# A change to a kernel

A Trainium2 kernel in Tile. Each change is traced through the code before it is run; then its result is given, and at the end why.

## The inputs

The reference program's inputs, by name, type and shape:

~~~text
x: float32 [128, 32, 256]
ctx_1024: float32 [128, 257, 256]
L0_xattn_Wq: float32 [256, 256]
L0_xattn_bq: float32 [256]
L0_xattn_Wk: float32 [256, 256]
L0_xattn_bk: float32 [256]
L0_xattn_Wv: float32 [256, 256]
L0_xattn_bv: float32 [256]
L0_attn_Wq: float32 [128, 256]
L0_attn_bq: float32 [128]
L0_attn_Wk: float32 [128, 256]
L0_attn_bk: float32 [128]
L0_attn_Wv: float32 [128, 256]
L0_attn_bv: float32 [128]
L0_attn_Wo: float32 [256, 128]
L0_attn_bo: float32 [256]
L0_ffn_w1: float32 [1024, 256]
L0_ffn_w2: float32 [256, 1024]
L1_xattn_wq: float32 [16, 16, 16]
L1_xattn_bq: float32 [16, 16]
L1_xattn_wk: float32 [16, 16, 16]
L1_xattn_bk: float32 [16, 16]
L1_xattn_wv: float32 [16, 16, 16]
L1_xattn_bv: float32 [16, 16]
L1_xattn_wo: float32 [256, 256]
L1_xattn_bo: float32 [256]
L1_attn_Wq: float32 [256, 256]
L1_attn_bq: float32 [256]
L1_attn_Wk: float32 [256, 256]
L1_attn_bk: float32 [256]
L1_attn_Wv: float32 [256, 256]
L1_attn_bv: float32 [256]
L1_ffn_router_w: float32 [8, 256]
L1_ffn_w1: float32 [8, 256, 1024]
L1_ffn_w2: float32 [8, 1024, 256]
~~~

## The kernel

This version passes the check below. Parts that the changes do not touch are left out, as marked.

~~~python
from contextlib import ExitStack
import concourse.bass as bass
import concourse.tile as tile
from concourse import mybir
from concourse._compat import with_exitstack
from concourse.masks import make_identity
F32 = mybir.dt.float32
BF16 = mybir.dt.bfloat16
I32 = mybir.dt.int32
AF = mybir.ActivationFunctionType
ALU = mybir.AluOpType
AX = mybir.AxisListType
PSUM = bass.MemoryType.PSUM
DRAM = bass.MemoryType.DRAM
P = 128
D = 256
# ... lines 17 to 24 stand in the diff
MAX_RB = 4
TS = 128
IDW = 16
MASKED = -1e30
MAGIC = 12582912.0
EPS = 1e-5
# ... lines 31 to 34 left out
def routed_together(G):
    few = [2, 1, 1]
    left = max(0, G - sum(few))
    return [MAX_RB] * (left // MAX_RB) + [1] * (left % MAX_RB + G - left - sum(few) * (G > sum(few))) + few * (G > sum(few))
def rounds_of_tiles(together):
    per, most, pairs = [], 0, 0
    for n in together:
        pairs += 2 * n * P
        full = max(0, pairs // TS - E + 1)
        per.append(full - most)
# ... lines 45 to 47 left out
class Slots:
    def __init__(self, items):
        self.free = [(0.0, i, t) for i, t in enumerate(items)]
        self.waiting = []
class Thread:
    def __init__(self, work, rank, at):
        self.work, self.rank, self.at = work, rank, at
# ... lines 55 to 57 left out
class Order:
    LAG = {"PE": 150.0, "DVE": 70.0, "ACT": 70.0, "POOL": 90.0, "SP": 3500.0}
# ... lines 60 to 62 left out
    def __init__(self):
# ... lines 64 to 66 left out
        self.now = None
    def thread(self, work, rank, at=None):
        t = Thread(work, rank, self.now.at if at is None else at)
        outer, self.now = self.now, t
        self.go_on(t, None)
        self.now = outer
        return t
    def give(self, slots, item):
        at = self.now.at
        if slots.waiting:
            t = min(slots.waiting, key=lambda t: t.rank)
            slots.waiting.remove(t)
            t.at = max(t.at, at)
            outer, self.now = self.now, t
            self.go_on(t, item)
            self.now = outer
        else:
            slots.free.append((at, len(slots.free), item))
    def go_on(self, t, value):
        while True:
            try:
                ask = t.work.send(value)
            except StopIteration:
                t.done = t.at
                for w in t.waiting:
                    w.at = max(w.at, t.at)
                    outer, self.now = self.now, w
                    self.go_on(w, None)
                    self.now = outer
                return
            value = None
            if isinstance(ask, Slots):
                if not ask.free:
                    ask.waiting.append(t)
# ... lines 101 to 105 left out
            elif isinstance(ask, float):
                t.at += ask
            elif isinstance(ask, Thread):
                if ask.done is None:
                    ask.waiting.append(t)
                    return
                t.at = max(t.at, ask.done)
            else:
                t.ask = ask
                self.ready.append(t)
                return
    def run(self):
        while self.ready:
            best = None
            for t in self.ready:
                for choice in t.ask:
                    begin = max(t.at, self.until[choice[0]])
# ... lines 123 to 126 left out
                    key = (begin, t.rank, begin + ns)
# ... lines 128 to 131 left out
            if len(t.ask) > 1:
                ends = [max(t.at, self.until[c[0]]) + c[1] + self.SPARE.get(c[0], 0.0) for c in t.ask]
# ... lines 134 to 138 left out
            begin = max(t.at, self.until[choice[0]])
            choice[2]()
            self.until[choice[0]] = begin + ns
            t.at = begin + ns + (choice[4] if len(choice) > 4 else self.LAG[choice[0]])
            t.ask = None
            outer, self.now = self.now, t
            self.go_on(t, None)
            self.now = outer
        self.span = max(self.until.values())
@with_exitstack
def perceiver(ctx: ExitStack, tc: tile.TileContext, a: dict, out: bass.AP):
    nc = tc.nc
    n_tok = a["x"].shape[0]
    G = n_tok // P
    TOGETHER = routed_together(G)
    CAP = capacity(n_tok)
    REG = region(n_tok)
    ROUNDS = rounds_of_tiles(TOGETHER)
# ... lines 157 to 160 left out
    const = ctx.enter_context(tc.tile_pool(name="const", bufs=1))
    dram = ctx.enter_context(tc.tile_pool(name="dram", bufs=1, space=DRAM))
    small = ctx.enter_context(tc.tile_pool(name="small", bufs=6))
    x_rows = dram.tile([n_tok + P, D], F32, name="x_rows")
    slot_ids = dram.tile([n_slots, IDW], I32, name="slot_ids")
    def cload(name, shape, dtype=F32, eng=None):
        t = const.tile(shape, dtype, name=name)
        (eng or nc.sync).dma_start(t, a[name])
        return t
    cols = cload("cols", [P, 14])
    rows = const.tile([P, 3, D], F32, name="rows")
    nc.sync.dma_start(rows, a["rows"][0:3].partition_broadcast(P))
    wv0 = cload("wv0", [P, 2, D])
    wqa = cload("wqa", [P, 2, P])
    wka = cload("wka", [P, 2, P])
# ... lines 176 to 181 stand in the diff
    nc.scalar.dma_start(bv0, a["rows"][3].partition_broadcast(P))
    nc.vector.tensor_scalar_mul(bv0, bv0, 1.0 / 16)
    ident = const.tile([P, P], F32, name="ident")
    make_identity(nc, ident)
    identb = const.tile([P, P], BF16, name="identb")
    nc.vector.tensor_copy(identb, ident)
# ... lines 188 to 191 left out
    def keep_where(t, pattern, base, mult, fill, op=ALU.is_ge):
        nc.gpsimd.affine_select(
            out=t, in_=t, pattern=pattern, compare_op=op, fill=fill, base=base, channel_multiplier=mult
        )
    def blocks(t, size, fill):
        keep_where(t, [[-S, NB], [0, size]], 0, 1, fill)
        keep_where(t, [[S, NB], [0, size]], S - 1, -1, fill)
    causal = const.tile([P, P], F32, name="causal")
    nc.gpsimd.memset(causal, 0.0)
    blocks(causal, S, MASKED)
# ... lines 202 to 204 left out
    blocks(band, S, MASKED)
# ... lines 206 to 211 left out
    own4 = const.tile([P, 4], F32, name="own4")
    nc.vector.tensor_tensor(own4, own8[:, 0:4], own8[:, 4:8], ALU.add)
    same_q = const.tile([P, S], F32, name="same_q")
    nc.gpsimd.memset(same_q, 0.0)
    for h in range(4):
        keep_where(same_q, [[-1, S]], -S * h, 1, 1.0, ALU.not_equal)
    own_b = const.tile([P, NB], F32, name="own_b")
    nc.gpsimd.memset(own_b, 1.0)
    keep_where(own_b, [[-S, NB]], 0, 1, 0.0)
    keep_where(own_b, [[S, NB]], S - 1, -1, 0.0)
    own2 = const.tile([P, 2], F32, name="own2")
    nc.vector.tensor_tensor(own2, own4[:, 0:2], own4[:, 2:4], ALU.add)
    to_own = const.tile([P, 2, 2, 2, 2, 16], F32, name="to_own")
    nc.gpsimd.memset(to_own, 0.0)
    for c in range(2):
        for i in range(2):
            for h in range(2):
                lo = (2 * c + h) * S
                nc.gpsimd.memset(to_own[lo : lo + S, i, c, i, h, :], 1.0)
    before = const.tile([P, P], F32, name="before")
# ... lines 232 to 241 left out
    logits = const.tile([P, G, E], F32, name="logits")
# ... lines 243 to 262 left out
    with tc.tile_pool(name="prep", bufs=1) as prep, tc.tile_pool(name="ps_p", bufs=3, space=PSUM) as ps_m:
# ... lines 264 to 271 left out
        for wq, wk, n, fold, fold_b, fold_c, scale in (
            ("wq0", "wk0", 0, fold0, fold0_b, fold0_c, 1.0), ("wql", "wkl", 8, foldl, foldl_b, foldl_c, 1.0 / 16),
        ):
            wq, wk = pload(wq, [P, 2, D]), pload(wk, [P, 2, D])
            bq, bk = cols[:, n : n + 2], cols[:, n + 2 : n + 4]
            for jc in range(2):
# ... lines 278 to 282 left out
                nc.vector.tensor_scalar_mul(fold[:, jc, :], fps, scale)
# ... lines 284 to 296 left out
            nc.vector.tensor_scalar_mul(fold_b, cps[:, 0:2], scale)
            if n == 0:
                nc.vector.tensor_copy(fold0_u, cps[:, 2:4])
            else:
                nc.vector.tensor_scalar_mul(wvl[:, :, D], cps[:, 2:4], scale)
            nc.vector.tensor_scalar_mul(fold_c, cps[:, 4:5], scale)
# ... lines 303 to 305 left out
        for c in range(2):
# ... lines 307 to 315 left out
            nc.vector.tensor_scalar(fold1_b[:, c, :], own2, b1, None, ALU.mult)
# ... lines 317 to 326 left out
        for n, (name, shape, wq) in enumerate((("w1", [P, 2, FF], w1q), ("w2", [P, 8, D], w2q))):
# ... lines 328 to 330 left out
            part = small.tile([P, 1], F32, name="part")
            nc.vector.tensor_reduce(part, wf, AX.X, ALU.add, apply_absolute_value=True)
            tot = ps_m.tile([P, 1], F32, name="tot", tag="m")
            nc.tensor.matmul(tot, lhsT=ones, rhs=part, start=True, stop=True)
            s = wscale[:, n : n + 1]
            nc.vector.tensor_scalar(s, tot, 1.0 / (FF * D), EPS, ALU.mult, ALU.max)
            inv = small.tile([P, 1], F32, name="inv")
            nc.vector.reciprocal(inv, s)
            nc.vector.tensor_scalar(wf, wf, inv, -1.0, ALU.mult, ALU.max)
            nc.vector.tensor_scalar(wf, wf, 1.0, MAGIC, ALU.min, ALU.add)
            nc.vector.tensor_scalar(wqf, wf, MAGIC, None, ALU.subtract)
            nc.vector.tensor_scalar_mul(s, s, 1.0 / 127.0)
# ... lines 343 to 356 stand in the diff
    rows_mid = Slots(
        [(keep.tile([P, 2, TS], F32, name=f"xTm{i}"), keep.tile([P, 8, TS], F32, name=f"hT{i}")) for i in range(2)]
    )
# ... lines 360 to 368 stand in the diff
            self.parts = [self.all[:, i * size : (i + 1) * size] for i in range(of)]
            self.back = 0
    def side_by_side(name, n, of, size, view):
        got = []
        for i in range(0, n, of):
            g = Parts(name, i, min(of, n - i), size)
            got += [(view(t), g) for t in g.parts]
# ... lines 376 to 382 stand in the diff
        got = yield slots
        to_take[id(slots)] -= 1
        if to_take[id(slots)] == 0:
            while slots.free:
                late(slots, slots.free.pop()[2])
# ... lines 388 to 398 left out
    whole = Slots([None])
    ffn = Slots(
        [
            (
                keep.tile([P, FF], F32, name=f"h{i}"), keep.tile([P, 2, P], BF16, name=f"xqT{i}"),
                keep.tile([P, 8, P], BF16, name=f"hqT{i}"),
# ... lines 405 to 408 left out
    class Lane:
        part = {
            "qx": ("wide", 0, 2 * D), "qT": ("wide", 0, D), "sm": ("wide", D, P), "pTa": ("wide", D + P, P),
# ... lines 412 to 415 left out
        def __call__(self, name, *shape):
            if name in self.part:
                of, lo, n = self.part[name]
                t = self(of, 2 * D)[:, lo : lo + n]
                return t if len(shape) == 1 else t.rearrange(self.dims[len(shape)], **dict(zip("abcd", shape)))
            if name not in self.made:
# ... lines 422 to 429 stand in the diff
        return [("DVE", ns, emit)]
    def act(ns, emit, table=None):
        return [("ACT", ns, emit, table)] if table else [("ACT", ns, emit)]
    def pool(ns, emit):
        return [("POOL", ns, emit)]
    def copy(out, in_, n):
        return [
            ("ACT", 160 + 0.82 * n, lambda: nc.scalar.copy(out, in_)),
            ("DVE", 160 + 1.03 * n, lambda: nc.vector.tensor_copy(out, in_)),
        ]
    def less_magic(out, in_, n):
        return [
            ("ACT", 160 + 0.86 * n, lambda: nc.scalar.activation(out, in_, AF.Copy, bias=-MAGIC)),
            ("DVE", 160 + 1.03 * n, lambda: nc.vector.tensor_scalar(out, in_, MAGIC, None, ALU.subtract)),
        ]
    def load_context(b, got):
        kT = yield from taken_from(keysT)
        yield [("SP", 1000, lambda: nc.sync.dma_start(kT[0], a["ctxT"][b]))]
        kn = yield from taken_from(keys)
        yield [("SP", 1000, lambda: nc.sync.dma_start(kn[0], a["ctx"][b]))]
        got.append((kT, kn))
    def layernorm(ln, xg):
        st, mv, rstd, xn = ln("st", 6), ln("mv", 2), ln("rstd", 1), ln("xn", D)
# ... lines 453 to 460 left out
        yield dve(415, lambda: nc.vector.tensor_scalar(xn, xg, mv[:, 0:1], rstd, ALU.subtract, ALU.mult))
        return xn
    def transposed(ln, x, name):
        t = ln(name, 2, P)
        ps = yield ps_g
        pt = ps[:, 0:D].rearrange("p (c t) -> p c t", c=2)
        def turn():
            for c in range(2):
                nc.tensor.transpose(pt[:, c, :], x[:, c * P : (c + 1) * P], ident)
        yield pe(250, turn)
        yield copy(t, pt, D)
        order.give(ps_g, ps)
        return t
    def over_tokens(col, n):
        return col.unsqueeze(2).to_broadcast([P, n, P])
    def plus_row(xg, row):
        yield dve(330, lambda: nc.vector.tensor_tensor(xg, xg, row, ALU.add))
    def products(out, pairs):
        for n, (lhsT, rhs) in enumerate(pairs):
            nc.tensor.matmul(out, lhsT=lhsT, rhs=rhs, start=n == 0, stop=n == len(pairs) - 1)
    def folded_queries(xnT, ps, w):
        for oc in range(2):
            products(
# ... lines 484 to 497 stand in the diff
        xn = yield from layernorm(ln, xg)
        xb = order.thread(plus_row(xg, bv0), rank)
        xnT = yield from transposed(ln, xn, "xnT")
        qT, qb, nm, sums, ri = ln("qT", 2, P), ln("qb", 1), ln("nm", 1), ln("sums", 1), ln("ri", 1)
        ps = yield ps_g
        cps = ps[:, 256:257]
        def queries():
            folded_queries(xnT, ps, fold0)
            products(cps, [(xnT[:, kc, :], fold0_u[:, kc : kc + 1]) for kc in range(2)])
# ... lines 507 to 513 left out
        yield dve(160, lambda: nc.vector.tensor_tensor(qb, cps, fold0_c, ALU.add))
        order.give(ps_g, ps)
        yield loaded
        sps = yield ps_g
        def scores():
            for c in range(2):
                for b in range(NB):
                    nc.tensor.matmul(
                        sps[b * S : (b + 1) * S, 0:SK], lhsT=qT[:, c, b * S : (b + 1) * S], rhs=kv[b][0][0][:, c, :],
# ... lines 523 to 529 stand in the diff
            nc.vector.tensor_scalar(nm, nm, qb, qb, ALU.subtract, ALU.add)
        yield dve(690, top)
        e = yield probs
# ... lines 533 to 561 stand in the diff
        yield pe(860, lambda: products(ops[:, 0:D], [(aT[:, dc, :], wv0[:, dc, :]) for dc in range(2)]))
        yield xb
        def finish():
            nc.vector.reciprocal(ri, sums)
            nc.vector.tensor_scalar_mul(ri, ri, 1.0 / 16)
            nc.vector.scalar_tensor_tensor(xg, ops[:, 0:D], ri, xg, ALU.mult, ALU.add)
        yield dve(800, finish)
        order.give(ps_g, ops)
    def masked_softmax(ln, sps, mask, scale, qb=None):
        sm, mx, nm, sums, ri = ln("sm", P), ln("mx", 1), ln("nm", 1), ln("sums", 1), ln("ri", 1)
        def top():
            nc.vector.tensor_tensor_reduce(
                out=sm, in0=sps[:, 0:P], in1=mask, scale=1.0, scalar=-3.0e38, op0=ALU.add, op1=ALU.max, accum_out=mx
            )
            if qb is None:
                nc.vector.tensor_scalar_mul(nm, mx, -scale)
            else:
                nc.vector.tensor_scalar(mx, mx, qb, None, ALU.add)
                nc.vector.scalar_tensor_tensor(nm, mx, -scale, qb, ALU.mult, ALU.add)
        yield dve(520 if qb is None else 680, top)
        order.give(ps_g, sps)
        yield act(
            590, lambda: nc.scalar.activation(sm, sm, AF.Exp, bias=nm, scale=scale, accum_out=sums), "exp"
        )
        ps = yield ps_g
        pT = ln("pTa", P)
        yield pe(125, lambda: nc.tensor.transpose(ps[:, 0:P], sm, ident))
        yield copy(pT, ps[:, 0:P], P)
        order.give(ps_g, ps)
        return pT, ri, lambda: nc.vector.reciprocal(ri, sums)
    def self_attention_0(g, ln, rank):
        xg = ln.x
        xn = yield from layernorm(ln, xg)
        xb = order.thread(plus_row(xg, rows[:, 1, :]), rank)
        xnT = yield from transposed(ln, xn, "xnT")
        qkT, v, oT = ln("qT", 2, P), ln("xn", D), ln("oT", P)
        ps = yield ps_g
        qkp = ps[:, 0:D].rearrange("p (c t) -> p c t", c=2)
        vps = ps[:, D : D + P]
        def project():
            for n, w in enumerate((wqa, wka)):
                products(qkp[:, n, :], [(w[:, kc, :], xnT[:, kc, :]) for kc in range(2)])
            products(vps, [(xnT[:, kc, :], wva[:, kc, :]) for kc in range(2)])
# ... lines 605 to 608 left out
        sps = yield ps_g
        yield pe(215, lambda: products(sps[:, 0:P], [(qkT[:, 0, :], qkT[:, 1, :])]))
        pT, ri, invert = yield from masked_softmax(ln, sps, causal, 128.0**-0.5)
        ops = yield ps_g
        yield pe(215, lambda: products(ops[:, 0:P], [(v[:, 0:P], pT)]))
        yield copy(oT, ops[:, 0:P], P)
        order.give(ps_g, ops)
        yps = yield ps_g
        yield pe(430, lambda: products(yps[:, 0:D], [(oT, woa)]))
        yield xb
        def finish():
            invert()
            nc.vector.scalar_tensor_tensor(xg, yps[:, 0:D], ri, xg, ALU.mult, ALU.add)
        yield dve(650, finish)
        order.give(ps_g, yps)
    def rounded(ln, v, n):
        am, sc, worth = ln("am", 1), ln("sc", 1), ln(f"worth{n}", 1)
        def scale():
            nc.vector.tensor_reduce(am, v, AX.X, ALU.max, apply_absolute_value=True)
            nc.vector.tensor_scalar(worth, am, EPS, wscale[:, n : n + 1], ALU.max, ALU.mult)
            nc.vector.tensor_scalar(am, am, EPS, 1.0 / 127.0, ALU.max, ALU.mult)
            nc.vector.reciprocal(sc, am)
        yield dve(640 + v.shape[1], scale)
        yield dve(200 + 0.53 * v.shape[1], lambda: nc.vector.tensor_scalar(v, v, sc, MAGIC, ALU.mult, ALU.add))
        return worth
    def feed_forward_0(g, ln):
        xg = ln.x
        xn = yield from layernorm(ln, xg)
        worth = yield from rounded(ln, xn, 0)
        buf = yield ffn
        h, xqT, hqT = buf
        ps = yield ps_g
        pt = ps[:, 0:D].rearrange("p (c t) -> p c t", c=2)
        def turn():
            for c in range(2):
                nc.tensor.transpose(pt[:, c, :], xn[:, c * P : (c + 1) * P], ident)
        yield pe(250, turn)
        yield less_magic(xqT, pt, D)
        order.give(ps_g, ps)
        def half(f):
            hps = yield ps_g
            yield pe(
                440, lambda: products(hps, [(xqT[:, kc, :], w1q[:, kc, f * 512 : (f + 1) * 512]) for kc in range(2)])
            )
            yield act(
                690, lambda: nc.scalar.activation(h[:, f * 512 : (f + 1) * 512], hps, AF.Gelu, scale=worth), "gelu"
            )
            order.give(ps_g, hps)
        other = order.thread(half(1), order.now.rank)
        yield from half(0)
        yield other
        worth = yield from rounded(ln, h, 1)
        def quarter(n):
            ps = yield ps_g
            pt = ps.rearrange("p (c t) -> p c t", c=4)
            def turn():
                for c in range(4):
                    nc.tensor.transpose(pt[:, c, :], h[:, (4 * n + c) * P : (4 * n + c + 1) * P], ident)
            yield pe(500, turn)
            yield less_magic(hqT[:, 4 * n : 4 * n + 4, :], pt, 512)
            order.give(ps_g, ps)
        other = order.thread(quarter(1), order.now.rank)
# ... lines 671 to 673 left out
        yield pe(900, lambda: products(yps[:, 0:D], [(hqT[:, fc, :], w2q[:, fc, :]) for fc in range(8)]))
        order.give(ffn, buf)
        yield dve(485, lambda: nc.vector.scalar_tensor_tensor(xg, yps[:, 0:D], worth, xg, ALU.mult, ALU.add))
        order.give(ps_g, yps)
    def cross_attention_1(g, ln, rank, loaded, kv):
        xg = ln.x
# ... lines 680 to 686 stand in the diff
            for c in range(2):
                products(ps[:, c * P : (c + 1) * P], [(fold1[:, c, :], xnT[:, c, :])])
                products(cps[:, 8 * c : 8 * c + 8], [(xnT[:, c, :], fold1_u[:, c, :])])
        yield pe(900, queries)
        yield dve(175, lambda: nc.vector.tensor_tensor(qb_tok, cps, fold1_c, ALU.add))
        spread = ln("spread", 4, NB, 4)
        def moved():
            yield dve(
                200,
                lambda: nc.vector.tensor_tensor(
                    spread, qb_tok.rearrange("p (ch r) -> p ch r", ch=4).unsqueeze(2).to_broadcast([P, 4, NB, 4]),
                    own_b.unsqueeze(1).unsqueeze(3).to_broadcast([P, 4, NB, 4]), ALU.mult,
                ),
            )
            out = ps[:, 288:304]
            def move():
                for ch in range(4):
                    nc.tensor.matmul(
                        out[ch * S : (ch + 1) * S], lhsT=same_q, rhs=spread[:, ch].rearrange("p b r -> p (b r)"),
# ... lines 706 to 712 stand in the diff
                out_q, in_q = qx[:, c, :, h, :], ps[:, c * P : (c + 1) * P].rearrange("p (b q) -> p b q", b=NB)
                m, b = own2[:, h : h + 1], fold1_b[:, c, h : h + 1]
                yield [
# ... lines 716 to 725 stand in the diff
            kT, kn = kv[b][0]
            sps = yield ps_s
            def scores():
# ... lines 729 to 747 stand in the diff
                    yield t
                if hf["avp"] is None:
                    def taken():
                        hf["avp"] = yield ps_g
                    if not hf["asked"]:
                        hf["asked"].append(order.thread(taken(), order.now.rank))
                    yield hf["asked"][0]
# ... lines 755 to 788 stand in the diff
            order.give(probs, e)
            for _, av in both:
                yield av
            give_back(keys, kn)
        def half(n):
            hf = halves[n]
            for t in [order.thread(batch(b, hf), (rank[0], 1 + b)) for b in (2 * n, 2 * n + 1)]:
                yield t
            avp = hf["avp"].rearrange("p (sb n) -> p sb n", sb=4)
            own = aT[:, n].rearrange("p s (b q) -> p (s b) q", b=2)
            for k in range(4):
                part = avp[:, :, k * S : (k + 1) * S]
                if k == 0:
                    yield dve(350, lambda: nc.vector.tensor_scalar(own, part, own4[:, 0:1], None, ALU.mult))
                else:
                    yield dve(
                        350,
                        lambda: nc.vector.scalar_tensor_tensor(own, part, own4[:, k : k + 1], own, ALU.mult, ALU.add),
                    )
            order.give(ps_g, hf["avp"])
        second = []
        first = order.thread(half(0), (rank[0], 1))
# ... lines 811 to 835 stand in the diff
            lambda: nc.vector.tensor_tensor(
# ... lines 837 to 843 stand in the diff
        yield dve(425, lambda: nc.vector.tensor_tensor(xg, ops[:, 0:D], xg, ALU.add))
        order.give(ps_g, ops)
    def self_attention_1(g, ln):
        xg = ln.x
        xn = yield from layernorm(ln, xg)
        xnT = yield from transposed(ln, xn, "xnT")
        qT, v, qb = ln("qT", 2, P), ln("xn", D), ln("qb", 1)
        ps = yield ps_g
        yield pe(860, lambda: folded_queries(xnT, ps, foldl))
# ... lines 853 to 859 left out
        sps = yield ps_g
        yield pe(430, lambda: products(sps[:, 0:P], [(qT[:, oc, :], xnT[:, oc, :]) for oc in range(2)]))
        vps = yield ps_g
        yield pe(870, lambda: products(vps[:, 0 : D + 1], [(xnT[:, kc, :], wvl[:, kc, :]) for kc in range(2)]))
        def values():
            nc.vector.tensor_tensor(qb, vps[:, D : D + 1], foldl_c, ALU.add)
# ... lines 866 to 868 left out
        pT, ri, invert = yield from masked_softmax(ln, sps, band, 1.0, qb)
        ops = yield ps_g
        yield pe(430, lambda: products(ops[:, 0:D], [(pT, v)]))
        def finish():
            invert()
            nc.vector.scalar_tensor_tensor(xg, ops[:, 0:D], ri, xg, ALU.mult, ALU.add)
        yield dve(650, finish)
        order.give(ps_g, ops)
    def router(g, ln):
        xg = ln.x
        sent = [order.thread(locked(at_out, "POOL", 1000, lambda: nc.gpsimd.dma_start(out[g * P : (g + 1) * P, :], xg)), order.now.rank)]
        xn = yield from layernorm(ln, xg)
        sent.append(
            order.thread(locked(at_rows, "POOL", 1000, lambda: nc.gpsimd.dma_start(x_rows[g * P : (g + 1) * P, :], xn)), order.now.rank)
        )
        xT = yield from transposed(ln, xn, "xnT")
        ps = yield ps_g
        yield pe(430, lambda: products(ps[:, 0:E], [(xT[:, kc, :], wr[:, kc, :]) for kc in range(2)]))
# ... lines 887 to 905 left out
    def over_experts(t, shape):
        return t.unsqueeze(len(shape) - 1).to_broadcast(shape)
# ... lines 908 to 910 left out
    def route(r):
# ... lines 912 to 957 left out
        ps = yield ps_g
        rps = ps[:, 0 : 4 * RB * E].rearrange("p (n k i e) -> p n k i e", n=2, k=2, i=RB)
# ... lines 960 to 965 left out
        rank = made("rank", 2, RB, E)
        pos, of, ins, slot = (made(n, 2, RB) for n in ("pos", "of", "in_expert", "slot"))
        tmp = made("tmp", 2, RB, E)
        both = made("both", RB, E)
# ... lines 970 to 1013 left out
        nothing = keep.tile([P, D], F32, name="nothing")
# ... lines 1015 to 1039 left out
    def tiles_of_round(r):
        n = ROUNDS[r]
        work, last = route_work, r == len(ROUNDS) - 1
# ... lines 1043 to 1045 left out
        full, start, upto, of, took = (work.tile([P, E], F32, name=f"t_{x}") for x in ("full", "start", "upto", "of", "took"))
        te = [P, n, E]
        past, one = (work.tile([P, NT, E], F32, name=f"t_{x}")[:, 0:n] for x in ("past", "one"))
        row, some = (work.tile([P, NT], F32, name=f"t_{x}")[:, 0:n] for x in ("row", "some"))
        i_row, i_exp = (work.tile([P, n], I32, name=f"i_{x}{r}") for x in ("row", "exp"))
        over = lambda t: t.unsqueeze(1).to_broadcast(te)
        tiles = iota_t[:, 0:n].unsqueeze(2).to_broadcast(te)
# ... lines 1053 to 1059 left out
        def sums():
# ... lines 1061 to 1087 left out
        order.now.made = i_row, i_exp
# ... lines 1089 to 1096 left out
    def expert_tile(r, t, i_row, i_exp):
        after = sum(TOGETHER[: r + 1]) + 0 + (t + 0) // 2
# ... lines 1099 to 1103 left out
        def weights(src, into):
# ... lines 1105 to 1107 left out
            into.append(w)
            yield 5500.0
        def both_weights():
            yield in_turn
            for src, into, there in ((a["w1_moe"], w1, 0), (a["w2_moe"], w2, 1)):
# ... lines 1113 to 1115 left out
                into.append(w)
                landed.append(order.thread(pause(5500.0), order.now.rank))
            order.give(in_turn, None)
        landed = []
        loaded = order.thread(both_weights(), order.now.rank)
# ... lines 1121 to 1125 left out
        ps = yield ps_g
        pt = ps[:, 0:D].rearrange("p (c t) -> p c t", c=2)
        def turn():
            for c in range(2):
                nc.tensor.transpose(pt[:, c, :], xt[:, c * P : (c + 1) * P], ident)
        yield pe(230, turn)
        order.give(rows_in, xt)
        xT, hT = mid
        yield copy(xT, pt, D)
# ... lines 1135 to 1138 left out
        for half in range(2):
            hps = yield ps_g
            for f in range(0, 4, 2):
                def hidden():
                    for i in range(2):
                        n = f + i
                        products(
                            hps[:, n * TS : (n + 1) * TS],
                            [(wk[:, kc, (4 * half + n) * P : (4 * half + n + 1) * P], xT[:, kc, :]) for kc in range(2)],
                        )
                yield pe(890, hidden)
            yield act(690, lambda: nc.scalar.activation(hT[:, 4 * half : 4 * half + 4, :].rearrange("p f t -> p (f t)"), hps, AF.Gelu), "gelu")
# ... lines 1151 to 1166 left out
        yield [
            ("DVE", 425, lambda: nc.vector.tensor_scalar(y, yps[:, 0:D], gate, None, ALU.mult)),
# ... lines 1169 to 1172 left out
        order.give(rows_out, y)
        order.give(ids_of, ids)
    route_work = main.enter_context(tc.tile_pool(name="route_work", bufs=1))
    rounds_done = []
    def load(g, kv):
        yield whole
# ... lines 1179 to 1184 stand in the diff
        rank = order.now.rank
        x = yield tokens
        there = order.thread(tokens_of(g, x), rank)
        ln = yield lanes
        ln.x = x
        kv = []
        loaded = order.thread(load(g, kv), rank)
        yield there
        yield from cross_attention_0(g, ln, rank, loaded, kv)
        yield from self_attention_0(g, ln, rank)
        kv = [[] for _ in range(NB)]
        loaded = [order.thread(load_context(g * NB + b, kv[b]), (g, 1 + b)) for b in range(NB)]
        yield from feed_forward_0(g, ln)
        yield from cross_attention_1(g, ln, rank, loaded, kv)
# ... lines 1199 to 1201 left out
        order.give(tokens, x)
    def all_groups():
        for g in range(G):
            done_groups.append(order.thread(group(g), (g, 0)))
        g = 0
        for r, n in enumerate(TOGETHER):
            g += n
            routed.append(order.thread(route_after(r, done_groups[g - n : g], routed[-1:] or [tables_set]), (g, 0)))
# ... lines 1210 to 1216 left out
    with tc.manual_schedule():
        tables_set = order.thread(set_tables(), (-1, 0), 0.0)
        order.thread(all_groups(), (-1, 0), 0.0)
        order.run()
    main.close()
def laid_out(i):
    import numpy as np
    f = {k: np.asarray(v) for k, v in i.items()}
    a = {}
    def in_chunks(w):
# ... lines 1227 to 1235 stand in the diff
        [
            col(n)
            for n in (
                "L0_xattn_bq", "L0_xattn_bk", "L1_xattn_bq", "L1_xattn_bv", "L1_attn_bq", "L1_attn_bk",
                "L0_attn_bq", "L0_attn_bk",
            )
# ... lines 1242 to 1244 left out
    rows = np.zeros((5, D), np.float32)
# ... lines 1246 to 1248 left out
    a["wq0"] = in_chunks(f["L0_xattn_Wq"].T)
    a["wk0"] = in_chunks(f["L0_xattn_Wk"].T)
    a["wv0"] = in_chunks(f["L0_xattn_Wv"])
    for n, name in (("wqa", "Wq"), ("wka", "Wk"), ("wva", "Wv")):
        a[n] = in_chunks(f[f"L0_attn_{name}"].T)
    a["woa"] = f["L0_attn_Wo"].T
    a["w1"] = in_chunks(f["L0_ffn_w1"].T)
    a["w2"] = in_chunks(f["L0_ffn_w2"].T)
    bdq, bdk = (np.zeros((P, 2, P), np.float32) for _ in range(2))
    bdb = np.zeros((P, 2, 8), np.float32)
    for h in range(NH):
        c, p = h // 8, 16 * (h % 8)
        bdq[p : p + 16, c, p : p + 16] = f["L1_xattn_wq"][h]
        bdk[p : p + 16, c, p : p + 16] = f["L1_xattn_wk"][h]
        bdb[p : p + 16, c, 4 * (h % 2) + h % 8 // 2] = f["L1_xattn_bk"][h]
    a["bdq"], a["bdk"], a["bdb"] = bdq, bdk, bdb
    bdv = np.zeros((P, 2, P), np.float32)
    for h in range(NH):
        s, p = h // 4 % 2, 64 * (h // 8) + 16 * (h % 4)
# ... lines 1268 to 1273 stand in the diff
    a["wvl"] = in_chunks(f["L1_attn_Wv"])
    a["wr"] = in_chunks(f["L1_ffn_router_w"].T)
    w1 = f["L1_ffn_w1"].reshape(E, 2, P, FF).transpose(0, 2, 1, 3).reshape(E * P, 2 * FF)
    w2 = f["L1_ffn_w2"].reshape(E, 8, P, D).transpose(0, 2, 1, 3).reshape(E * P, 2 * FF)
    a["w1_moe"], a["w2_moe"] = w1, w2
    return {k: np.ascontiguousarray(v) for k, v in a.items()}
# ... lines 1280 to 1291 left out
def kernel(**inputs):
# ... lines 1293 to 1297 left out
    return r.results[0]["out"][: x.shape[0] * x.shape[1]].reshape(x.shape)
~~~

## The check

Each version is built for the chip and then run in the instruction-level simulator with its race detector on. The run must end, and the outputs must be finite and agree with the reference within bounds. A version can fail by a data race, a semaphore race, a deadlock, NaN or inf, wrong values, a read of memory that it has not written, or a refusal by the build. The simulator fills memory that was never written with NaN and refuses most reads of bytes that still belong to an earlier tile. Tile gives a tile its slot at its first write; tiles of one tag take their slots in the order in which the code first writes them, while other ready work may be reordered; a deadlock over slots is found when the kernel is built. The race detector takes semaphore waits and drains, with what follows from them, as order. Queue order serves between TensorE's matmuls and transposes, except in the row-tile case below; on another engine it does not order a compute instruction's write after an earlier compute instruction's read, whatever the distance. It also counts as data races, when nothing orders them, two engines on one PSUM bank and 32-partition quadrant, reads included; two matmuls from different row tiles of one tiling mode into one bank and quadrant; and two Pool instructions in which different Q7 cores both read or both write the same 16 partitions, the cores being counted from each operand's start partition. A wait on an engine's compute instruction covers its earlier compute instructions. Most reads of SBUF or PSUM bytes last written under another tensor's name are refused, padding included.

## Change 1, to the kernel above

~~~diff
--- before.py
+++ after.py
@@ -17,8 +17,8 @@
 S = 32
 NB = 4
 SK = 257
-KC = 86
-NKC = 3
+NKC = 2
+LK = NKC * P
 NH = 16
 FF = 1024
 E = 8
@@ -176,6 +176,8 @@
     wva = cload("wva", [P, 2, P])
     woa = cload("woa", [P, D])
     wr = cload("wr", [P, 2, E])
+    last_s = cload("last_s", [P, G, 2, NB])
+    last_v = cload("last_v", [P, G, 2, NB])
     wvl = const.tile([P, 2, D + 1], F32, name="wvl")
     nc.sync.dma_start(wvl[:, :, 0:D], a["wvl"])
     bv0 = const.tile([P, D], F32, name="bv0")
@@ -343,14 +345,13 @@
     main = ExitStack()
     keep = main.enter_context(tc.tile_pool(name="keep", bufs=1))
     ps_keep = main.enter_context(tc.tile_pool(name="ps_keep", bufs=1, space=PSUM))
-    LANES = min(5, G)
+    LANES = min(6, G)
     order = Order()
-    ps_s = Slots([ps_keep.tile([P, 4, 512], F32, name="sps")])
-    ps_g = Slots([ps_keep.tile([P, 512], F32, name=f"ps{i}") for i in range(4)])
-    probs = [keep.tile([P, 4, NKC * KC], F32, name=f"probs{i}") for i in range(2)]
-    for t in probs:
-        nc.gpsimd.memset(t[:, :, SK : NKC * KC], 0.0)
-    tokens = Slots([keep.tile([P, D], F32, name=f"x{i}") for i in range(7)])
+    n_s = 1
+    ps_s = Slots([ps_keep.tile([P, 4, LK], F32, name=f"sps{i}") for i in range(n_s)])
+    ps_g = Slots([ps_keep.tile([P, 512], F32, name=f"ps{i}") for i in range(8 - 2 * n_s)])
+    probs = Slots([keep.tile([P, 4 * LK + 1], F32, name=f"probs{i}") for i in range(2)])
+    tokens = Slots([keep.tile([P, D], F32, name=f"x{i}") for i in range(8)])
     halves_w = Slots([keep.tile([P, 2 * FF], F32, name=f"w{i}") for i in range(3)])
     in_turn = Slots([None])
     rows_in = Slots([keep.tile([P, D], F32, name=f"xt{i}") for i in range(3)])
@@ -360,9 +361,8 @@
     rows_out = Slots([keep.tile([P, D], F32, name=f"y{i}") for i in range(2)])
     ids_of = Slots([keep.tile([P, IDW], I32, name=f"ids{i}") for i in range(8)])
     at_slots, at_rows, at_out = (Slots([None]) for _ in range(3))
-    probs = Slots(probs)
-    probsT = Slots([keep.tile([KC, NKC, 2, P], F32, name=f"probsT{i}") for i in range(3)])
-    nms = Slots([keep.tile([P, 4], F32, name=f"nm4{i}") for i in range(2)])
+    probsT = Slots([keep.tile([P, 2, NKC, P], F32, name=f"probsT{i}") for i in range(3)])
+    last_rows = Slots([keep.tile([P, D], F32, name=f"last{i}") for i in range(2)])
     class Parts:
         def __init__(self, name, n, of, size):
             self.all = keep.tile([P, of * size], F32, name=f"{name}{n}")
@@ -376,7 +376,7 @@
         return got
     keysT = Slots(side_by_side("kT", 12, 4, 2 * SK, lambda t: t.rearrange("p (c k) -> p c k", c=2)))
     keys = Slots(
-        side_by_side("kn", 12, 3, NKC * D, lambda t: t[0:KC].rearrange("p (c d) -> p c d", c=NKC))
+        side_by_side("kn", 12, 4, NKC * D, lambda t: t.rearrange("p (c d) -> p c d", c=NKC))
     )
     to_take = {id(keysT): 2 * G * NB, id(keys): 2 * G * NB}
     def taken_from(slots):
@@ -422,8 +422,6 @@
                 self.made[name] = keep.tile([P, *shape], F32, name=f"{name}_{self.i}")
             return self.made[name]
     lanes = Slots([Lane(i) for i in range(LANES)])
-    def chunk(c):
-        return min(KC, SK - c * KC)
     def pe(ns, emit):
         return [("PE", ns, emit)]
     def dve(ns, emit):
@@ -484,14 +482,15 @@
                 ps[:, oc * P : (oc + 1) * P],
                 [(w[:, kc, oc * P : (oc + 1) * P], xnT[:, kc, :]) for kc in range(2)],
             )
-    def over_keys(out, e, i):
+    def over_keys(out, e, n):
         ps = yield ps_g
-        pt = ps[0:KC, 0 : NKC * P].rearrange("p (c t) -> p c t", c=NKC)
+        pt = ps[:, 0 : n * LK].rearrange("p (i c t) -> p i c t", i=n, c=NKC)
         def turn():
-            for c in range(NKC):
-                nc.tensor.transpose(pt[:, c, :], e[:, i, c * KC : (c + 1) * KC], ident)
-        yield pe(380, turn)
-        yield copy(out, pt, NKC * P)
+            for i in range(n):
+                for c in range(NKC):
+                    nc.tensor.transpose(pt[:, i, c, :], e[:, i * LK + c * P : i * LK + (c + 1) * P], ident)
+        yield pe(240 * n, turn)
+        yield copy(out, pt, n * LK)
         order.give(ps_g, ps)
     def cross_attention_0(g, ln, rank, loaded, kv):
         xg = ln.x
@@ -523,7 +522,7 @@
                         start=c == 0, stop=c == 1,
                     )
         yield pe(900, scores)
-        for kT, _ in kv:
+        for kT, _ in kv[0:NB]:
             give_back(keysT, kT)
         def top():
             nc.vector.tensor_reduce(nm, sps[:, 0:SK], AX.X, ALU.max, negate=True)
@@ -533,29 +532,31 @@
         yield act(
             670,
             lambda: nc.scalar.activation(
-                e[:, 0, 0:SK], sps[:, 0:SK], AF.Exp, bias=nm, scale=1.0, accum_out=sums
+                e[:, 0:SK], sps[:, 0:SK], AF.Exp, bias=nm, scale=1.0, accum_out=sums
             ),
             "exp",
         )
         order.give(ps_g, sps)
         pT = yield probsT
-        yield from over_keys(pT[:, :, 0, :], e, 0)
+        p_last = ln("p_last", 1)
+        yield dve(150, lambda: nc.vector.tensor_copy(p_last, e[:, LK:SK]))
+        yield from over_keys(pT[:, 0:1], e, 1)
         order.give(probs, e)
         aps = yield ps_g
         def average():
             for c in range(NKC):
-                n = chunk(c)
                 for b in range(NB):
                     nc.tensor.matmul(
-                        aps[b * S : (b + 1) * S, 0:D], lhsT=pT[0:n, c, 0, b * S : (b + 1) * S], rhs=kv[b][1][0][0:n, c, :],
+                        aps[b * S : (b + 1) * S, 0:D], lhsT=pT[:, 0, c, b * S : (b + 1) * S], rhs=kv[b][1][0][:, c, :],
                         start=c == 0, stop=c == NKC - 1,
                     )
-        yield pe(1350, average)
+        yield pe(920, average)
         order.give(probsT, pT)
-        for _, kn in kv:
+        for _, kn in kv[0:NB]:
             give_back(keys, kn)
-        av = ln("xn", D)
-        yield copy(av, aps[:, 0:D], D)
+        av, last = ln("xn", D), kv[NB]
+        yield dve(430, lambda: nc.vector.scalar_tensor_tensor(av, last, p_last, aps[:, 0:D], ALU.mult, ALU.add))
+        order.give(last_rows, last)
         order.give(ps_g, aps)
         aT = yield from transposed(ln, av, "xnT")
         ops = yield ps_g
@@ -680,7 +681,8 @@
         xn = yield from layernorm(ln, xg)
         xb = order.thread(plus_row(xg, bo1), rank)
         xnT = yield from transposed(ln, xn, "xnT")
-        qx, qb_tok, qb = ln("qx", 2, NB, 2, S), ln("qb_tok", NH), ln("qb1", NB, 4)
+        qx, qb_tok, qbl = ln("qx", 2, NB, 2, S), ln("qb_tok", NH), ln("qb1", 2, NB, 4)
+        qb, last = qbl[:, 0], qbl[:, 1]
         ps = yield ps_g
         cps = ps[:, D : D + NH]
         def queries():
@@ -706,7 +708,6 @@
                         start=True, stop=True,
                     )
             yield pe(450, move)
-            yield copy(qb.rearrange("p b r -> p (b r)"), out, 16)
         moved = order.thread(moved(), rank)
         for c in range(2):
             for h in range(2):
@@ -716,10 +717,30 @@
                     ("DVE", 405, lambda: nc.vector.tensor_scalar(out_q, in_q, m, b, ALU.mult, ALU.add)),
                     ("ACT", 457, lambda: nc.scalar.activation(out_q, in_q, AF.Identity, bias=b, scale=m)),
                 ]
-        yield moved
-        order.give(ps_g, ps)
+        kl = ln("kl", 2, NB, 4)
+        def last_scores():
+            yield dve(
+                200,
+                lambda: nc.vector.tensor_tensor(
+                    kl, last_s[:, g].unsqueeze(3).to_broadcast([P, 2, NB, 4]),
+                    own_b.unsqueeze(1).unsqueeze(2).to_broadcast([P, 2, NB, 4]), ALU.mult,
+                ),
+            )
+            def tiny():
+                for b in range(NB):
+                    for c in range(2):
+                        nc.tensor.matmul(
+                            ps[64 * c : 64 * c + 64, 304 + 4 * b : 308 + 4 * b],
+                            lhsT=qx[:, c, b].rearrange("p h q -> p (h q)"), rhs=kl[:, c, b, :], start=True, stop=True,
+                        )
+            yield pe(450, tiny)
+            yield moved
+            yield copy(qbl.rearrange("p n b r -> p (n b r)"), ps[:, 288:320], 32)
+            order.give(ps_g, ps)
+        beside = order.thread(last_scores(), rank)
         sums = ln("sums16", 2, 2, NB)
         aT = ln("aT1", 2, 2, 2 * S)
+        nms = ln("nm16", NB, 4)
         halves = [{"avp": None, "asked": []} for _ in range(2)]
         def batch(b, hf):
             yield loaded[b]
@@ -729,19 +750,21 @@
                 for r in range(4):
                     for c in range(2):
                         nc.tensor.matmul(
-                            sps[64 * c : 64 * c + 64, r, 0:SK],
+                            sps[64 * c : 64 * c + 64, r, :],
                             lhsT=qx[32 * r : 32 * r + 32, c, b].rearrange("p h q -> p (h q)"),
-                            rhs=kT[0][32 * r : 32 * r + 32, c, :],
+                            rhs=kT[0][32 * r : 32 * r + 32, c, 0:LK],
                             start=True, stop=True, tile_position=(32 * r, 64 * c),
                         )
             yield pe(650, scores)
             give_back(keysT, kT)
-            nm = yield nms
+            nm = nms[:, b]
+            yield beside
             def top():
-                nc.vector.tensor_reduce(nm, sps[:, :, 0:SK], AX.X, ALU.max, negate=True)
-                nc.vector.tensor_tensor(nm, nm, qb[:, b, :], ALU.subtract)
-                nc.vector.tensor_tensor(nm, nm, qb[:, b, :], ALU.add)
-            yield dve(1550, top)
+                nc.vector.tensor_reduce(nm, sps, AX.X, ALU.max)
+                nc.vector.tensor_tensor(nm, nm, last[:, b], ALU.max)
+                nc.vector.scalar_tensor_tensor(nm, nm, -1.0, qb[:, b], ALU.mult, ALU.subtract)
+                nc.vector.tensor_tensor(nm, nm, qb[:, b], ALU.add)
+            yield dve(1700, top)
             e = yield probs
             def average(s, tails, pT):
                 for t in tails:
@@ -755,34 +778,31 @@
                 avp = hf["avp"].rearrange("p (s b n) -> p s b n", s=2, b=2)
                 def products_of_keys():
                     for k in range(NKC):
-                        n = chunk(k)
                         for c in range(2):
                             nc.tensor.matmul(
                                 avp[64 * c : 64 * c + 64, s, b % 2, :],
-                                lhsT=kn[0][0:n, k, c * P + s * 64 : c * P + s * 64 + 64],
-                                rhs=pT[0:n, k, :, c * 64 : c * 64 + 64],
+                                lhsT=kn[0][:, k, c * P + s * 64 : c * P + s * 64 + 64],
+                                rhs=pT[:, :, k, c * 64 : c * 64 + 64],
                                 start=k == 0, stop=k == NKC - 1,
                             )
-                yield pe(810, products_of_keys)
+                yield pe(290, products_of_keys)
                 order.give(probsT, pT)
             both = []
             for s in range(2):
                 pT = yield probsT
-                tails = []
                 for i in range(2):
                     r = 2 * s + i
                     yield act(
                         670,
                         lambda: nc.scalar.activation(
-                            e[:, r, 0:SK], sps[:, r, 0:SK], AF.Exp, bias=nm[:, r : r + 1], scale=1.0,
+                            e[:, r * LK : (r + 1) * LK], sps[:, r, :], AF.Exp, bias=nm[:, r : r + 1], scale=1.0,
                             accum_out=sums[:, i, s, b : b + 1],
                         ),
                         "exp",
                     )
-                    tails.append(order.thread(over_keys(pT[:, :, i, :], e, r), order.now.rank))
+                tails = [order.thread(over_keys(pT, e[:, 2 * s * LK :], 2), order.now.rank)]
                 both.append((tails, order.thread(average(s, tails, pT), order.now.rank)))
             order.give(ps_s, sps)
-            order.give(nms, nm)
             for tails, _ in both:
                 for t in tails:
                     yield t
@@ -811,25 +831,42 @@
         second = order.thread(half(1), (rank[0], 3))
         yield first
         yield second
-        ri, rx = ln("ri16", 2, 8), qx.rearrange("p i b h q -> p i (b h) q")
-        yield dve(255, lambda: nc.vector.reciprocal(ri, sums.rearrange("p i s b -> p i (s b)")))
-        for i in range(2):
+        p_l, ri = ln("p_l", NB, 4), ln("ri16", 2, 2, 2, NB)
+        yield dve(160, lambda: nc.vector.tensor_tensor(p_l, last, nms, ALU.add))
+        yield act(230, lambda: nc.scalar.activation(p_l, p_l, AF.Exp), "exp")
+        by_r = p_l.rearrange("p b (s i) -> p i s b", s=2)
+        def inverse():
+            nc.vector.tensor_tensor(sums, sums, by_r, ALU.add)
+            nc.vector.reciprocal(ri[:, 0], sums)
+            nc.vector.tensor_tensor(ri[:, 1], by_r, ri[:, 0], ALU.mult)
+        yield dve(500, inverse)
+        e = yield probs
+        rx = e[:, 0 : 4 * LK].rearrange("p (w n q) -> p w n q", w=2, q=S)
+        for w in range(2):
             yield dve(
-                410,
+                690,
                 lambda: nc.vector.tensor_tensor(
-                    rx[:, i], ri[:, i].unsqueeze(2).to_broadcast([P, 8, S]),
-                    same_q.unsqueeze(1).to_broadcast([P, 8, S]), ALU.mult,
+                    rx[:, w], ri[:, w].rearrange("p i s b -> p (i s b)").unsqueeze(2).to_broadcast([P, 16, S]),
+                    same_q.unsqueeze(1).to_broadcast([P, 16, S]), ALU.mult,
                 ),
             )
         rps = yield ps_g
-        yield pe(
-            860,
-            lambda: products(
-                rps[:, 0:D],
-                [(to_own[:, i].rearrange("p a b c d -> p (a b c d)"), rx[:, i].rearrange("p n q -> p (n q)")) for i in range(2)],
-            ),
-        )
-        aR = ln("xn", D)
+        for w in range(2):
+            yield pe(
+                860,
+                lambda: products(
+                    rps[:, w * D : (w + 1) * D],
+                    [
+                        (
+                            to_own[:, i].rearrange("p a b c d -> p (a b c d)"),
+                            rx[:, w, 8 * i : 8 * i + 8].rearrange("p n q -> p (n q)"),
+                        )
+                        for i in range(2)
+                    ],
+                ),
+            )
+        order.give(probs, e)
+        aR, al = ln("xn", D), ln("xnT", 2, P).rearrange("p c t -> p (c t)")
         in_order = lambda t: t.rearrange("p (s n t) -> p s n t", s=2, n=2)
         yield dve(
             430,
@@ -837,7 +874,15 @@
                 in_order(aR), aT.rearrange("p n s t -> p s n t"), in_order(rps[:, 0:D]), ALU.mult
             ),
         )
+        yield dve(
+            430,
+            lambda: nc.vector.tensor_tensor(
+                al.rearrange("p (n q) -> p n q", q=S), rps[:, D : 2 * D].rearrange("p (n q) -> p n q", q=S),
+                last_v[:, g].rearrange("p s b -> p (s b)").unsqueeze(2).to_broadcast([P, 8, S]), ALU.mult,
+            ),
+        )
         order.give(ps_g, rps)
+        yield dve(330, lambda: nc.vector.tensor_tensor(aR, aR, al, ALU.add))
         ops = yield ps_g
         yield pe(860, lambda: products(ops[:, 0:D], [(aR[:, s * P : (s + 1) * P], wvo1[:, s, :]) for s in range(2)]))
         yield xb
@@ -1179,6 +1224,9 @@
         for b in range(NB):
             yield from load_context(g * NB + b, kv)
         order.give(whole, None)
+        last = yield last_rows
+        yield [("SP", 1000, lambda: nc.sync.dma_start(last, a["ctx_last"][g * NB : (g + 1) * NB].unsqueeze(1).to_broadcast([NB, S, D])))]
+        kv.append(last)
     def tokens_of(g, x):
         yield [("SP", 1200, lambda: nc.sync.dma_start(x, a["x"][g * P : (g + 1) * P, :]))]
     def group(g):
@@ -1227,9 +1275,8 @@
         return w.reshape(-1, P, w.shape[1]).transpose(1, 0, 2)
     n_b = f["x"].shape[0]
     a["x"] = f["x"].reshape(n_b * S, D)
-    ctx = np.zeros((n_b, NKC * KC, D), np.float32)
-    ctx[:, :SK] = f["ctx_1024"]
-    a["ctx"] = ctx.reshape(n_b, NKC, KC, D).transpose(0, 2, 1, 3)
+    a["ctx"] = f["ctx_1024"][:, :LK].reshape(n_b, NKC, P, D).transpose(0, 2, 1, 3)
+    last = a["ctx_last"] = f["ctx_1024"][:, LK]
     a["ctxT"] = f["ctx_1024"].reshape(n_b, SK, 2, P).transpose(0, 3, 2, 1)
     col = lambda n: f[n].reshape(-1, P).T
     a["cols"] = np.concatenate(
@@ -1268,6 +1315,8 @@
         bdv[p : p + 16, s, p : p + 16] = f["L1_xattn_wv"][h]
     a["bdv"] = bdv
     in_pairs = lambda w: w.reshape(2, 2, 64, -1).transpose(0, 2, 1, 3).reshape(P, 2, -1)
+    a["last_s"] = in_chunks(last.T).reshape(P, 2, -1, NB).transpose(0, 2, 1, 3)
+    a["last_v"] = in_pairs(last.T).reshape(P, 2, -1, NB).transpose(0, 2, 1, 3)
     a["wo1"] = in_pairs(f["L1_xattn_wo"].T)
     a["cols"][:, 6:8] = in_pairs(f["L1_xattn_bv"].reshape(D, 1))[:, :, 0]
     a["wql"], a["wkl"] = in_chunks(f["L1_attn_Wq"].T), in_chunks(f["L1_attn_Wk"].T)
~~~

### Trace

1. Hunks, in order.
- Constants: `KC = 86, NKC = 3` becomes `NKC = 2`, `LK = NKC * P` = 256. SK stays 257, so one key (index 256) is handled apart.
- Constant loads `last_s`, `last_v`, [P, G, 2, NB].
- Pools: LANES 5 to 6; `ps_s` goes from [P, 4, 512] to [P, 4, LK]; `ps_g` from 4 to 6 tiles; `probs` becomes flat, 4*LK+1 columns, memset dropped; 8 tokens; `probsT` full height; `nms` slots removed; `last_rows` added; `keys` 512 columns, all 128 partitions.
- `chunk` removed; `over_keys` does n rows per PSUM tile.
- `cross_attention_0`: last key through `p_last` and `last`.
- `cross_attention_1`: `qbl`, `kl`, thread `beside`, matmuls `tiny`, new score layout, `nms` in the lane, new tail with `p_l`, `ri`, `rx` in a probs tile, second half of `rps`, `al`.
- `load` adds a DMA; host layouts change.

2. PSUM space. `sps0` is 4*256*4 = 4096 bytes, 2 banks. `range(8 - 2 * n_s)` gives 6 tiles of 2048 bytes, 6 banks. The total is 8. The `ps_p` pool sits in its own `with`, which ends before `main = ExitStack()`. The space fits.

3. SBUF space. `keys` falls from 12*768*4 = 36864 to 12*512*4 = 24576 bytes, and `probsT` from 9216 to 6144. Added are 1 KiB of tokens, 2 KiB of `last_rows`, the two small constants, a sixth lane and, in every lane, `p_last`, `kl`, `nm16`, `p_l` and a larger `qb1` and `ri16`. The lane's parts are partly left out, so no total can be formed; the printed savings of about 15 KiB are of the size of the growth.

4. Is everything in `probs` written before it is read, with the memset gone? In `cross_attention_0` the Exp writes `e[:, 0:SK]`, columns 0..256. `p_last` reads `e[:, LK:SK]`, column 256, and the transposes read 0..255. In `batch`, r = 0 writes 0..255 and r = 3 writes 768..1023. `over_keys(pT, e[:, 2 * s * LK :], 2)` at s = 1 reads 512..1023, after both Exps of that s. This closes.

5. Host order of the last key. `in_chunks(last.T)` is (P, 2, n_b), reshaped to (P, 2, G, NB) and transposed to (P, G, 2, NB), as `cload` expects. `kl[p, c, b, r]` is `last_s` times `own_b[p, r]`, nonzero only where p // 32 = r. So `tiny` gives the score of row group r in column 304 + 4b + r. `qbl` copied from 288:320 has qb first, then last, in (b, r) order. The values agree.

6. `ps` lifetime in the new thread. `last_scores` starts after all four `qx` emissions, reads `kl` after its DVE write, waits with `yield moved`, copies, then gives `ps`. `queries` uses 0..271, `move` 288..303, `tiny` 304..319. `start=True` clears bits and not data, and no accumulation group is open there. Every batch waits with `yield beside` before reading `last`. This closes.

7. Scores of `cross_attention_1`, by hand. The output is `sps[64 * c : 64 * c + 64, r, :]` with `tile_position=(32 * r, 64 * c)`. Row r now starts at byte r*256*4 = 1024r.
- r = 0: bytes 0..1023, bank 0 of the pair, row tile 0.
- r = 1: bytes 1024..2047, still bank 0, row tile 32.
- r = 2: bytes 2048..3071, bank 1, row tile 64.
- r = 3: bytes 3072..4095, bank 1, row tile 96.
With c = 0 both r = 0 and r = 1 write partitions 0..63, quadrants 0 and 1. The old rows of 512 columns gave each r its own bank.

8. Does anything order r = 0, c = 0 before r = 1, c = 0? The operands are 32 rows by 64 columns at partitions 0 and 32 of `qx`, so they are two row tiles of one tiling mode. The four matmuls between r = 0 and r = 1 starts are issued in one `scores()` function with only one c = 1 matmul between the pair. No other engine's result is consumed between them; `kT` and `qx` are ready for all eight. The Trainium skill's PSUM page says different row tiles may not access one bank at the same time and that software must synchronise them. It records a collision for two such writes in one bank and quadrant even at a few columns. TensorE queue order does not serve across these two row tiles of one tiling mode in one bank and quadrant, and Tile adds only that order between these two TensorE instructions. Disjoint columns do not help, since the conflict is by bank and quadrant. The question does not close: r = 0 against r = 1 in bank 0, and r = 2 against r = 3 in bank 1, conflict in the first batch.

9. Correction of a count in step 8: one matmul, not four, stands between the pair. The issue order is (0,0), (0,1), (1,0), (1,1). The finding stands.

10. Products over keys. `rhs=pT[:, :, k, ...]` is 128 by 2 by 64 and `lhsT` is 128 by 64 from fully loaded `kn`. There is one row tile, K = 128; the output has 128 columns. The products in `average` of `cross_attention_0` are K = 128 as well. These close.

11. Softmax tail. `nm` is −max − qb + qb, with max taken over `last` too; `p_l = exp(last + nms)`. `by_r` maps r = 2s+i to (i, s, b), as `sums[:, i, s, b]`. `rx` is 2*16*32 = 1024 columns, inside the tile. `rps` takes columns 0..255 and then 256..511, each group complete before the next. `scalar_tensor_tensor(av, last, p_last, aps...)` has one PSUM input. The DVE operands are legal.

12. Slots. `kv[0:NB]` leaves out `kv[NB]`, which is the `last` tile and is given back to `last_rows`. The new `e = yield probs` precedes `rps = yield ps_g`, while `cross_attention_0` holds a `ps_g` tile when it asks for `probs`. Six `ps_g` tiles make a stall less near, but the printed lines do not settle it for every schedule.

13. The DMA into `last` [128, 256] from a source of shape [NB, S, D] has equal element counts, 32768, in a different dim split. Whether the builder takes it is not shown by the printed lines, so a refusal is possible but unsupported.

14. Weighing. The row-tile conflict of step 8 follows from fixed addresses and fixed tile positions in every batch, on every schedule. The slot stall and the DMA shape are only possible. The forecast is a data race reported on the PSUM bank of `sps0`, between score matmuls of r = 0 and r = 1.

Verdict before the run: it fails with a data race (chance of passing: 6 in 100).

### Result

The version failed with a data race.

~~~text
PsumBankConflict: PSUM bank conflict (core 0): PE WRITE(sps0_339) and the earlier PE WRITE(sps0_339) both use PSUM bank 0, partitions 0-31, and nothing orders them: the earlier instruction is PE instruction #169 and engine PE is only synchronized with PE instructions through #168. PSUM collision: two Tensor Engine matmuls from different row tiles (stationary operands at SBUF partitions 0 and 32, tiling mode 32x64) write the same PSUM bank quadrant (partitions 0-63 and 0-63) without ordering. The PE array runs different row tiles of one tiling mode concurrently; on trn2 this is NRT error 1004 (PSUM_COLLISION) at 4 or more fp32 columns per matmul and silently wrong sums at 1-2 columns.
Prior Instruction I-738 :  PE Matmult wait:S[Activation_49]>=21 out=[dt.float32@sps0_339_set:[[1024, 64], [1, 256]]] in=[dt.float32@kT4_382_set+1542:[[2056, 32], [1, 256]], dt.float32@wide_0_448_set:[[512, 32], [1, 64]]] start_tensor_calc=True stop_tensor_calc=True tile_size=(32, 64) tile_position=(0, 0) 
Current Instruction I-740 :  PE Matmult out=[dt.float32@sps0_339_set+256:[[1024, 64], [1, 256]]] in=[dt.float32@kT4_382_set+67334:[[2056, 32], [1, 256]], dt.float32@wide_0_448_set+16384:[[512, 32], [1, 64]]] start_tensor_calc=True stop_tensor_calc=True tile_size=(32, 64) tile_position=(32, 0) 
~~~

## Trying a fix

Step 8 found this: instruction #169, I-738, is its r = 0, c = 0 matmul, and I-740, at `sps0` offset 256, its r = 1 partner. A repair must wait between them; a VectorE maximum placed there supplies one and keeps six `ps_g` tiles.

~~~diff
--- before.py
+++ after.py
@@ -747,6 +747,6 @@
             kT, kn = kv[b][0]
             sps = yield ps_s
-            def scores():
-                for r in range(4):
+            def scores(i):
+                for r in (i, i + 2):
                     for c in range(2):
                         nc.tensor.matmul(
@@ -756,14 +756,16 @@
                             start=True, stop=True, tile_position=(32 * r, 64 * c),
                         )
-            yield pe(650, scores)
+            nm = nms[:, b]
+            nm_i, sps_i = nm.rearrange("p (s i) -> p i s", i=2), sps.rearrange("p (s i) n -> p i s n", i=2)
+            for i in range(2):
+                yield pe(325, lambda: scores(i))
+                yield dve(700, lambda: nc.vector.tensor_reduce(nm_i[:, i], sps_i[:, i], AX.X, ALU.max))
             give_back(keysT, kT)
-            nm = nms[:, b]
             yield beside
             def top():
-                nc.vector.tensor_reduce(nm, sps, AX.X, ALU.max)
                 nc.vector.tensor_tensor(nm, nm, last[:, b], ALU.max)
                 nc.vector.scalar_tensor_tensor(nm, nm, -1.0, qb[:, b], ALU.mult, ALU.subtract)
                 nc.vector.tensor_tensor(nm, nm, qb[:, b], ALU.add)
-            yield dve(1700, top)
+            yield dve(500, top)
             e = yield probs
             def average(s, tails, pT):
~~~

Rows 0 and 2 use different banks. Their maximum waits for both, and rows 1 and 3 wait for that read because Tile serialises two engines on a bank. The later Exp orders the next batch after this one. PSUM stays at eight banks and no slot request is added. The changed schedule could still expose a slot stall or a second fault in the new softmax tail. Chance of passing: 77 in 100.

The patched version passed the check.

The pass bears out the cause, though the patched version was not run on a chip. The patch cures the fault: the first VectorE maximum makes the matmuls of rows 1 and 3 wait for those of rows 0 and 2. It keeps the two-bank score tile, six `ps_g` tiles and six lanes. It gives up running all four row tiles at once, and `kT` is held until the second maximum is emitted. The try is too strict in "A repair must wait between them": rows of 512 columns, as in the passing kernel, would also keep the row tiles apart, at the price of two `ps_g` tiles.

## Why change 1 failed

The deciding rule is on the Trainium skill's PSUM page: different row tiles of one tiling mode must not write one bank and quadrant unsynchronised. In the passing kernel, rows of 512 columns gave each r its own bank. That page reports error 1004 for such writes at 4 or more columns, and these have 256, so the same error is to be expected on a chip.

The trace in hindsight. Steps 7 and 8 decided it.

Step 8 is false in "The four matmuls between r = 0 and r = 1 starts": one matmul, (0,1), stands between the pair, as step 9 corrects.

The doubts of steps 12 and 13 are settled for the checked build and schedule. The patched version keeps the DMA into `last`, the six `ps_g` tiles and `e = yield probs` before `rps = yield ps_g`, and it passed. Other schedules remain untested. Step 3 forms no total because lane lines are left out; the version did build.

To carry over. When a change narrows the rows of a PSUM tile written by row-tiled matmuls, recompute each row's byte offset and check that different row tiles still land in different 2 KiB banks or quadrants, or that a wait orders those that share both bank and quadrant.
